# GpSimd program of the edge phases: order of the centring and normalising steps within a pipeline period

A Trainium2 kernel in raw Bass, reviewed for correctness before it was run.

## The reference

~~~python
import numpy as np
import jax
import jax.numpy as jnp
def _softmax(x, axis=-1):
    return jax.nn.softmax(x, axis=axis)
def _gelu(x):
    return jax.nn.gelu(x, approximate=True)
def _silu(x):
    return jax.nn.silu(x)
def _sigmoid(x):
    return jax.nn.sigmoid(x)
def _layernorm(x, axis=-1, eps=1e-05):
    m = jnp.mean(x, axis=axis, keepdims=True)
    v = jnp.var(x, axis=axis, keepdims=True)
    return (x - m) / jnp.sqrt(v + eps)
def _scatter_add(tgt, idx, src, axis=0):
    return tgt.at[idx].add(src)
def _segment_sum(src, seg, n):
    return jax.ops.segment_sum(src, seg, n)
kernel_name = 'mk_gnn_preln_d2_gnn_r64_387b68'
def setup_inputs(seed: int=0):
    np.random.seed(seed)
    _w = jnp.asarray
    def _rec_inputs():
        import jax
        import jax.numpy as jnp
        _gk = jax.random.key(seed)
        x = -0.0005121 + 1.001 * jax.random.normal(jax.random.fold_in(_gk, 1), (100000, 64), jnp.float32)
        src = jax.random.randint(jax.random.fold_in(_gk, 2), (25000,), 0, 100000, jnp.int32)
        dst = jax.random.randint(jax.random.fold_in(_gk, 3), (25000,), 0, 100000, jnp.int32)
        _o = jnp.argsort(dst, stable=True)
        src = src[_o]
        dst = dst[_o]
        edge_attr_64 = -9.77346e-05 + 0.999888 * jax.random.normal(jax.random.fold_in(_gk, 11), (25000, 64), jnp.float32)
        return (x, src, dst, edge_attr_64)
    x, src, dst, edge_attr_64 = _rec_inputs()
    def _L0_gnn_setup():
        import jax, jax.numpy as jnp
        import numpy as np
        N, E, D, H, L = (50000, 12500, 64, 4, 2)
        DH = D // H
        def layer_norm(h, g, b, eps=1e-05):
            mu = h.mean(-1, keepdims=True)
            var = ((h - mu) ** 2).mean(-1, keepdims=True)
            return (h - mu) / jnp.sqrt(var + eps) * g + b
        def exphormer_layer(h, edge_attr, src, dst, p):
            wq, wk, we, wv, wo, bo, g1, be1, w1, b1, w2, b2, g2, be2 = p
            n = h.shape[0]
            Qh = (h @ wq).reshape(n, H, DH)
            Kh = (h @ wk).reshape(n, H, DH)
            Vh = (h @ wv).reshape(n, H, DH)
            Eh = (edge_attr @ we).reshape(-1, H, DH)
            s = jnp.sum(Kh[src] * Qh[dst] * Eh, axis=-1, keepdims=True) / np.sqrt(DH)
            score = jnp.exp(jnp.clip(s, -5.0, 5.0))
            msg = Vh[src] * score
            wV = jax.ops.segment_sum(msg, dst, num_segments=n)
            Z = jax.ops.segment_sum(score, dst, num_segments=n)
            h_attn = (wV / (Z + 1e-06)).reshape(n, D)
            h1 = layer_norm(h + (h_attn @ wo + bo), g1, be1)
            ffn = jax.nn.relu(h1 @ w1 + b1) @ w2 + b2
            return layer_norm(h1 + ffn, g2, be2)
        key = jax.random.key(seed)
        ks = jax.random.split(key, 16)
        s = 1.0 / np.sqrt(D)
        inp = {'x': jax.random.normal(ks[0], (N, D), jnp.float32), 'edge_attr': jax.random.normal(ks[1], (E, D), jnp.float32), 'edge_index': jax.random.randint(ks[2], (2, E), 0, N, jnp.int64), 'WQ': jax.random.normal(ks[3], (L, D, D), jnp.float32) * s, 'WK': jax.random.normal(ks[4], (L, D, D), jnp.float32) * s, 'WE': jax.random.normal(ks[5], (L, D, D), jnp.float32) * s, 'WV': jax.random.normal(ks[6], (L, D, D), jnp.float32) * s, 'WO': jax.random.normal(ks[7], (L, D, D), jnp.float32) * s, 'bO': jnp.zeros((L, D), jnp.float32), 'ln1_g': jnp.ones((L, D), jnp.float32), 'ln1_b': jnp.zeros((L, D), jnp.float32), 'W1': jax.random.normal(ks[8], (L, D, 2 * D), jnp.float32) * s, 'b1': jnp.zeros((L, 2 * D), jnp.float32), 'W2': jax.random.normal(ks[9], (L, 2 * D, D), jnp.float32) * (1.0 / np.sqrt(2 * D)), 'b2': jnp.zeros((L, D), jnp.float32), 'ln2_g': jnp.ones((L, D), jnp.float32), 'ln2_b': jnp.zeros((L, D), jnp.float32)}
        return inp
    _L0_gnn_all = _L0_gnn_setup()
    _L0_gnn_in = {k: v for k, v in _L0_gnn_all.items() if k in ('WQ', 'WK', 'WE', 'WV', 'WO', 'bO', 'ln1_g', 'ln1_b', 'W1', 'b1', 'W2', 'b2', 'ln2_g', 'ln2_b')}
    del _L0_gnn_all
    def _L1_gnn_setup():
        import jax, jax.numpy as jnp
        import numpy as np
        import math
        N_NODES = 100000
        D = 64
        N_EDGES = 20000
        LN_EPS = 1e-05
        key = jax.random.key(seed)
        ks = jax.random.split(key, 8)
        x = jax.random.normal(ks[0], (N_NODES, D), dtype=jnp.float32)
        edge_index = jax.random.randint(ks[1], (2, N_EDGES), 0, N_NODES, dtype=jnp.int64)
        limit = 0.1 * math.sqrt(6.0 / (D + D))
        qk_w = jax.random.uniform(ks[2], (D, D), dtype=jnp.float32, minval=-limit, maxval=limit)
        v_w = jax.random.uniform(ks[3], (D, D), dtype=jnp.float32, minval=-limit, maxval=limit)
        o_w = jax.random.uniform(ks[4], (D, D), dtype=jnp.float32, minval=-limit, maxval=limit)
        qk_b = jnp.zeros((D,), dtype=jnp.float32)
        v_b = jnp.zeros((D,), dtype=jnp.float32)
        o_b = jnp.zeros((D,), dtype=jnp.float32)
        ln_g = jnp.ones((D,), dtype=jnp.float32)
        ln_b = jnp.zeros((D,), dtype=jnp.float32)
        return {'x': x, 'edge_index': edge_index, 'qk_w': qk_w, 'qk_b': qk_b, 'v_w': v_w, 'v_b': v_b, 'o_w': o_w, 'o_b': o_b, 'ln_g': ln_g, 'ln_b': ln_b}
    _L1_gnn_all = _L1_gnn_setup()
    _L1_gnn_in = {k: v for k, v in _L1_gnn_all.items() if k in ('qk_w', 'qk_b', 'v_w', 'v_b', 'o_w', 'o_b', 'ln_g', 'ln_b')}
    del _L1_gnn_all
    return {'x': x, 'src': src, 'dst': dst, 'edge_attr_64': edge_attr_64, 'L0_gnn_WQ': _L0_gnn_in['WQ'], 'L0_gnn_WK': _L0_gnn_in['WK'], 'L0_gnn_WE': _L0_gnn_in['WE'], 'L0_gnn_WV': _L0_gnn_in['WV'], 'L0_gnn_WO': _L0_gnn_in['WO'], 'L0_gnn_bO': _L0_gnn_in['bO'], 'L0_gnn_ln1_g': _L0_gnn_in['ln1_g'], 'L0_gnn_ln1_b': _L0_gnn_in['ln1_b'], 'L0_gnn_W1': _L0_gnn_in['W1'], 'L0_gnn_b1': _L0_gnn_in['b1'], 'L0_gnn_W2': _L0_gnn_in['W2'], 'L0_gnn_b2': _L0_gnn_in['b2'], 'L0_gnn_ln2_g': _L0_gnn_in['ln2_g'], 'L0_gnn_ln2_b': _L0_gnn_in['ln2_b'], 'L1_gnn_qk_w': _L1_gnn_in['qk_w'], 'L1_gnn_qk_b': _L1_gnn_in['qk_b'], 'L1_gnn_v_w': _L1_gnn_in['v_w'], 'L1_gnn_v_b': _L1_gnn_in['v_b'], 'L1_gnn_o_w': _L1_gnn_in['o_w'], 'L1_gnn_o_b': _L1_gnn_in['o_b'], 'L1_gnn_ln_g': _L1_gnn_in['ln_g'], 'L1_gnn_ln_b': _L1_gnn_in['ln_b']}
def reference(x, src, dst, edge_attr_64, L0_gnn_WQ, L0_gnn_WK, L0_gnn_WE, L0_gnn_WV, L0_gnn_WO, L0_gnn_bO, L0_gnn_ln1_g, L0_gnn_ln1_b, L0_gnn_W1, L0_gnn_b1, L0_gnn_W2, L0_gnn_b2, L0_gnn_ln2_g, L0_gnn_ln2_b, L1_gnn_qk_w, L1_gnn_qk_b, L1_gnn_v_w, L1_gnn_v_b, L1_gnn_o_w, L1_gnn_o_b, L1_gnn_ln_g, L1_gnn_ln_b):
    import jax
    import jax.numpy as jnp
    def _L0_gnn_ref(x, edge_attr, edge_index, WQ, WK, WE, WV, WO, bO, ln1_g, ln1_b, W1, b1, W2, b2, ln2_g, ln2_b):
        import jax, jax.numpy as jnp
        import numpy as np
        N, E, D, H, L = (50000, 12500, 64, 4, 2)
        DH = D // H
        def layer_norm(h, g, b, eps=1e-05):
            mu = h.mean(-1, keepdims=True)
            var = ((h - mu) ** 2).mean(-1, keepdims=True)
            return (h - mu) / jnp.sqrt(var + eps) * g + b
        def exphormer_layer(h, edge_attr, src, dst, p):
            wq, wk, we, wv, wo, bo, g1, be1, w1, b1, w2, b2, g2, be2 = p
            n = h.shape[0]
            Qh = (h @ wq).reshape(n, H, DH)
            Kh = (h @ wk).reshape(n, H, DH)
            Vh = (h @ wv).reshape(n, H, DH)
            Eh = (edge_attr @ we).reshape(-1, H, DH)
            s = jnp.sum(Kh[src] * Qh[dst] * Eh, axis=-1, keepdims=True) / np.sqrt(DH)
            score = jnp.exp(jnp.clip(s, -5.0, 5.0))
            msg = Vh[src] * score
            wV = jax.ops.segment_sum(msg, dst, num_segments=n)
            Z = jax.ops.segment_sum(score, dst, num_segments=n)
            h_attn = (wV / (Z + 1e-06)).reshape(n, D)
            h1 = layer_norm(h + (h_attn @ wo + bo), g1, be1)
            ffn = jax.nn.relu(h1 @ w1 + b1) @ w2 + b2
            return layer_norm(h1 + ffn, g2, be2)
        src = edge_index[0]
        dst = edge_index[1]
        h = x
        for l in range(L):
            p = (WQ[l], WK[l], WE[l], WV[l], WO[l], bO[l], ln1_g[l], ln1_b[l], W1[l], b1[l], W2[l], b2[l], ln2_g[l], ln2_b[l])
            h = exphormer_layer(h, edge_attr, src, dst, p)
        return h
    def _L1_gnn_ref(x, edge_index, qk_w, qk_b, v_w, v_b, o_w, o_b, ln_g, ln_b):
        import jax, jax.numpy as jnp
        import numpy as np
        import math
        N_NODES = 100000
        D = 64
        N_EDGES = 20000
        LN_EPS = 1e-05
        n = x.shape[0]
        qk = x @ qk_w.T + qk_b
        v = x @ v_w.T + v_b
        src = edge_index[0]
        dst = edge_index[1]
        scores = jnp.sum(qk[dst] * qk[src], axis=-1) / math.sqrt(v.shape[-1])
        scores = jnp.clip(scores, -5.0, 5.0)
        seg_max = jax.ops.segment_max(scores, dst, num_segments=n)
        e = jnp.exp(scores - seg_max[dst])
        seg_sum = jax.ops.segment_sum(e, dst, num_segments=n)
        attn = e / seg_sum[dst]
        out = jax.ops.segment_sum(attn[:, None] * v[src], dst, num_segments=n)
        out = out @ o_w.T + o_b
        h = out + x
        mu = jnp.mean(h, axis=-1, keepdims=True)
        var = jnp.mean(jnp.square(h - mu), axis=-1, keepdims=True)
        h = (h - mu) * jax.lax.rsqrt(var + LN_EPS)
        return h * ln_g + ln_b
    edge_index = jnp.stack([src, dst])
    h = jnp.maximum(_layernorm(x, axis=-1), 0.0)
    x = x + _L0_gnn_ref(h, edge_attr_64, edge_index, L0_gnn_WQ, L0_gnn_WK, L0_gnn_WE, L0_gnn_WV, L0_gnn_WO, L0_gnn_bO, L0_gnn_ln1_g, L0_gnn_ln1_b, L0_gnn_W1, L0_gnn_b1, L0_gnn_W2, L0_gnn_b2, L0_gnn_ln2_g, L0_gnn_ln2_b)
    h = jnp.maximum(_layernorm(x, axis=-1), 0.0)
    x = x + _L1_gnn_ref(h, edge_index, L1_gnn_qk_w, L1_gnn_qk_b, L1_gnn_v_w, L1_gnn_v_b, L1_gnn_o_w, L1_gnn_o_b, L1_gnn_ln_g, L1_gnn_ln_b)
    return x
_drawn_inputs = setup_inputs
def setup_inputs(seed=0):
    import zlib
    import numpy as np
    out = dict(_drawn_inputs(seed))
    spreads = {'L0_gnn_bO': (0.0, 0.1),
     'L0_gnn_ln1_g': (1.0, 0.2),
     'L0_gnn_ln1_b': (0.0, 0.1),
     'L0_gnn_b1': (0.0, 0.1),
     'L0_gnn_b2': (0.0, 0.1),
     'L0_gnn_ln2_g': (1.0, 0.2),
     'L0_gnn_ln2_b': (0.0, 0.1),
     'L1_gnn_qk_b': (0.0, 0.8),
     'L1_gnn_v_b': (0.0, 0.8),
     'L1_gnn_o_b': (0.0, 0.1),
     'L1_gnn_ln_g': (1.0, 0.2),
     'L1_gnn_ln_b': (0.0, 0.1)}
    factors = {'L1_gnn_qk_w': 8.0, 'L1_gnn_v_w': 8.0, 'L1_gnn_o_w': 8.0}
    for name, (base, spread) in spreads.items():
        noise = np.random.default_rng([zlib.crc32(name.encode()), seed]).standard_normal(out[name].shape)
        drawn = base * np.exp(spread * noise) if base else spread * noise
        out[name] = jnp.asarray(drawn.astype(out[name].dtype))
    for name, factor in factors.items():
        out[name] = (out[name] * factor).astype(out[name].dtype)
    return out
~~~

## The kernel before

This version passed the check below.

Parts that the change does not touch are left out, as marked.

~~~python
import concourse.bass as bass
from concourse import mybir
from contextlib import ExitStack
N, D, E = 100000, 64, 25000
HEADS = (4, 4, 1)
GP = 8
ROWS = 128 * GP
UNITS = -(-N // ROWS)
TAIL = (N - (UNITS - 1) * ROWS) // GP
EP, ET = 125, 200
EUNITS = ET // GP
PW = D + 4
EPS, ZEPS = 1e-5, 1e-6
LN_EXP_SET = 6
FAR = 1 << 20
PHASES = [(kind, layer) for layer in range(3) for kind in ("dense", "edge", "fix")]
RAW = [(k, l) for k, l in PHASES if l != 1 and k != "fix"]
def units(phase):
    return UNITS if phase[0] == "dense" else EUNITS
class Count:
    def __init__(self, sem, phases):
        self.sem, self.base, at = sem, {}, 2
# ... lines 23 to 58 left out
def build(nc, x, src, dst, edge_attr, WQ, WK, WE, WV, WO, bO, ln1_g, ln1_b, W1, b1, W2, b2, ln2_g, ln2_b,
          qk_w, qk_b, v_w, v_b, o_w, o_b, ln_g, ln_b, out):
    f32, i32 = mybir.dt.float32, mybir.dt.int32
    ALU, ACT, AX = mybir.AluOpType, mybir.ActivationFunctionType, mybir.AxisListType
    ctx = ExitStack()
    with ctx:
        ctx.enter_context(nc.allow_non_contiguous_dma(reason="columns of biases, and single edges"))
        def sb(name, shape, dt=f32):
            return ctx.enter_context(nc.sbuf_tensor(name, shape, dt))
        def pb(name, shape):
            return ctx.enter_context(nc.psum_tensor(name, shape, f32))
        def sem(name):
            return ctx.enter_context(nc.semaphore(name))
        def dram(name, shape):
            return nc.dram_tensor(name, shape, f32)
# ... lines 74 to 86 left out
        WKS, WVS, WQS, WES, WOS = (sb(name, [128, n, 128]) for name, n in
# ... lines 88 to 95 left out
        CENTRED = {"bO0": "cb0", "in1": "cb1", "ob": "cb2", "obf": "cbf", "y0": "zb0", "y1": "zb1"}
# ... lines 97 to 117 left out
        X = sb("X", [128, 2, 2 * GP, D])
        XM = sb("XM", [128, 2, 2 * GP, D])
        SQ0 = sb("SQ0", [128, 2, 2 * GP, D])
        N0 = sb("N0", [128, 2, 2 * GP, D])
        HT = sb("HT", [128, 2, 2, 4, 128])
# ... lines 123 to 125 left out
        NT = sb("NT", [128, 2, 512])
        HID = sb("HID", [128, 2, 512])
        ZT = sb("ZT", [128, 2, 4, 128])
        SQ2 = sb("SQ2", [128, 2, GP, D])
        N2 = sb("N2", [128, 2, GP, D])
        NG = sb("NG", [128, GP, D])
        XS = sb("XS", [128, GP, D])
        gain_row = sb("gain_row", [128, D])
        shift_row = sb("shift_row", [128, D])
        OUT = sb("OUT", [128, 2, GP, D])
        X2 = sb("X2", [128, 2, GP, D])
        EA = sb("EA", [128, 2, GP, D])
        EAT = sb("EAT", [128, 2, 4, 128])
        QS = sb("QS", [128, 512])
        PR = sb("PR", [128, 512])
        PR2 = sb("PR2", [128, 512])
        SC = sb("SC", [128, GP * 4])
        PAY = sb("PAY", [128, 2, PW, GP])
        FL = sb("FL", [128, 2, PW, GP])
        S = sb("S", [128, 2, PW, GP])
        SIN = sb("SIN", [128, 2, PW, GP])
        T = sb("T", [128, 2, PW, GP])
        ZR = sb("ZR", [128, 2, 2, 4, GP])
        ATT = sb("ATT", [128, 2, GP, D])
        ATTT = sb("ATTT", [128, 2, 4, 128])
        CB = sb("CB", [128, 2, GP])
        IN = sb("IN", [128, 2, GP])
        st0 = sb("st0", [128, 2, 5, 2 * GP])
        st2 = sb("st2", [128, 2, 4, GP])
        GB = sb("GB", [128, 2, 2 * GP, D])
        IB = sb("IB", [128, 2, 2 * GP], i32)
# ... lines 157 to 166 left out
        DENSE = [("dense", l) for l in range(3)]
        EDGE = [("edge", l) for l in range(3)]
        FIX = [("fix", l) for l in range(3)]
        UPD = DENSE + FIX
        FFN = [p for p in UPD if p[1] < 2]
        BACK = [p for p in UPD if p[1] > 0]
# ... lines 173 to 278 left out
        N_W = 2 * (len(pairs) + len(vectors)) + 1 + 2 * 6 + 1 + 2 * 3 + 2
# ... lines 280 to 327 left out
                    sp.dma_start(X[p, h, 0:GP, :], node_rows(table[ph[1]], u.n, p)).then_inc(ld_x.sems[h], 16)
                else:
                    sp.dma_start(X[:, h, :, :], ends[ph[1]][u.n, :, :, :]).then_inc(ld_x.sems[h], 16)
            def load_n(ph, u):
                if started(load_n, u):
                    return
                p, h = part(ph, u), u.slot
                w(sp, (tpe if ph[0] == "edge" else tp1).before(ph, u))
                if ph[0] == "dense":
                    sp.dma_start(N0[p, h, 0:GP, :], node_rows(normed1, u.n, p)).then_inc(ld_n.sems[h], 16)
                elif ph[0] == "edge":
                    sp.dma_start(N0[:, h, :, :], ends[1][u.n, :, :, :]).then_inc(ld_n.sems[h], 16)
                elif ph[1] == 1:
                    sp.dma_start(N0[:, h, 0:GP, :], ends[1][u.n, :, GP:2 * GP, :]).then_inc(ld_n.sems[h], 16)
                else:
                    sp.dma_start(N0[:, h, 0:GP, :], targets[ph[1]][u.n, :, :, :]).then_inc(ld_n.sems[h], 16)
            def load_r(ph, u):
                p, h = part(ph, u), u.slot
                w(sp, res.before(ph, u))
                if ph[0] == "dense":
                    sp.dma_start(X2[p, h, :, :], node_rows(x if ph[1] == 1 else x1, u.n, p)).then_inc(ld_r.sems[h], 16)
                else:
                    sp.dma_start(X2[:, h, :, :], ends[0 if ph[1] == 1 else 2][u.n, :, GP:2 * GP, :]).then_inc(ld_r.sems[h], 16)
            def load_ea(ph, u):
                if started(load_ea, u):
                    return
                w(sp, tpe.before(ph, u))
                e3 = edge_attr.rearrange("(p t) d -> p t d", t=ET)
                sp.dma_start(EA[0:EP, u.slot, :, :], e3[:, bass.ds(u.n * GP, GP), :]).then_inc(ld_ea.sems[u.slot], 16)
            def load_s(ph, u):
                if started(load_s, u):
                    return
                w(sp, ts.before(ph, u))
                sp.dma_start(SIN[:, u.slot, :, :], sums[ph[1]][u.n, :, :, :]).then_inc(ld_s.sems[u.slot], 16)
            def store_rows(ph, u):
                p, h = part(ph, u), u.slot
                w(sp, last(ph).done(ph, u))
                sp.dma_start(node_rows(result[ph[1]], u.n, p), leaving(ph)[p, h, :, :]).then_inc(st_out.sems[h], 16)
            def store_sums(ph, u):
                w(sp, sw.done(ph, u))
                sp.dma_start(sums[ph[1]][u.n, :, :, :], S[:, u.slot, :, :]).then_inc(st_s.sems[u.slot], 16)
            def store_targets(ph, u):
                w(sp, n0.done(ph, u))
                sp.dma_start(targets[ph[1]][u.n, :, :, :], N0[:, u.slot, GP:2 * GP, :]).then_inc(st_n.sems[u.slot], 16)
            def update(ph):
                end = -1 if ph in FFN else 0
                def body(at):
                    if ph in RAW:
                        for u in at(6 if ph[1] == 2 else 5):
                            load_x(ph, u)
                    else:
                        for u in at(4):
                            load_n(ph, u)
                    if ph in FIX:
                        for u in at(5):
                            load_s(ph, u)
                    if ph in DENSE:
                        for u in at(end):
                            store_rows(ph, u)
                    if ph in BACK:
                        for u in at(end + 2):
                            load_r(ph, u)
                return body
            def edges(ph):
                def body(at):
                    if ph in RAW:
                        for u in at(5):
                            load_x(ph, u)
                        for u in at(1):
                            store_targets(ph, u)
                    for u in at(3):
                        if ph not in RAW:
                            load_n(ph, u)
                        if ph[1] < 2:
                            load_ea(ph, u)
                    for u in at(-1):
                        store_sums(ph, u)
                return body
            def stored(slot, ph):
                for h in range(2):
                    w(sp, slot.done(ph, Unit((units(ph) + 1 - h) // 2 - 1, h)))
            def start_early(ph, *loads):
                for load_ in loads:
                    for k in range(2):
                        load_(ph, Unit(0, k))
                        early.append((load_, k))
            def ahead(ph):
                early.clear()
                l = ph[1]
                if ph[0] == "edge":
                    for h in range(2):
                        sp.wait_ge(ends_out[h], 16 * (l + 1) * ((EUNITS + 1 - h) // 2))
                    read = xm if ph in RAW else tp1
                    sp.wait_ge(read.sem, read.base[ph])
                    start_early(ph, load_x if ph in RAW else load_n)
                    if l < 2:
                        start_early(ph, load_ea)
                if ph[0] == "fix":
                    if ("edge", l) in st_n_phases:
                        stored(st_n, ("edge", l))
                    for k in (EUNITS - 1, EUNITS):
                        w(sp, st_s.before(("edge", l), Unit(0, k)))
                    start_early(ph, load_s)
                    sp.wait_ge(tpe.sem, tpe.base[ph])
                    start_early(ph, load_n)
            def run(ph):
                k = PHASES.index(ph)
                if ph[0] == "fix":
                    stored(st_s, ("edge", ph[1]))
                if ph[0] == "edge":
                    periods(sp, units(ph), -1, 5, edges(ph))
                    stored(st_out, ("dense", ph[1]))
                else:
                    periods(sp, units(ph), -1, 7, update(ph))
                if k + 1 < len(PHASES):
                    ahead(PHASES[k + 1])
                barrier(sp, ph)
            sp.wait_ge(ones_set, 3)
            start_early(PHASES[0], load_x)
            sp.wait_ge(prep, 4)
            for ph in PHASES:
                run(ph)
        @block.gpsimd
        def _(pool):
            for c in owner["pool"]:
                pool.sem_inc(c.sem, 2)
            pool.memset(ident[:, :], 0.0).then_inc(pool_set, 1)
            pool.wait_ge(pool_set, 1)
            pool.affine_select(out=ident[:, :], in_=ident[:, :], compare_op=ALU.not_equal, fill=1.0,
                               base=0, pattern=[[-1, 128]], channel_multiplier=1).then_inc(pool_set, 1)
            pool.wait_ge(idx_ready, 1)
            pool.drain().then_inc(prep, 1)
            def hold(sem_, value):
                pool.wait_ge(sem_, value)
                pool.sem_inc(passed, 1)
            def gather(l):
                before = l * EUNITS
                def fetch(u, h, k, *unit_before):
                    if l or not (isinstance(k, int) and k == 0):
                        hold(ends_out[h], 16 * (k + l * ((EUNITS + 1 - h) // 2)))
                    pool.tensor_copy(IB[:, h, :], gidx[:, bass.ds(u, 1), :].rearrange("p a k -> p (a k)")).then_inc(idx_copied, 1)
                    hold(idx_copied, idx_base[0] + u + 1)
                    for g in range(2 * GP):
                        if g == GP // 2 and unit_before:
                            put(*unit_before)
                        pool.indirect_dma_start(out=GB[:, h, g, :], out_offset=None, in_=table[l][:, :],
                                                in_offset=bass.IndirectOffsetOnAxis(ap=IB[:, h, g:g + 1], axis=0)
                                                ).then_inc(gathered[h], 16)
                def put(u, h, k):
                    hold(gathered[h], 16 * 2 * GP * (k + 1 + l * ((EUNITS + 1 - h) // 2)))
                    pool.dma_start(ends[l][u, :, :, :], GB[:, h, :, :]).then_inc(ends_out[h], 16)
                fetch(0, 0, 0)
                with pool.Fori(0, EUNITS // 2) as i:
                    fetch(2 * i + 1, 1, i, 2 * i, 0, i)
                    fetch(2 * i + 2, 0, i + 1, 2 * i + 1, 1, i)
                put(EUNITS - 1, 0, EUNITS // 2)
                idx_base[0] += EUNITS
                for h in range(2):
                    pool.wait_ge(ends_out[h], 16 * (l + 1) * ((EUNITS + 1 - h) // 2))
            idx_base = [0]
            def scatter(ph):
                def one(i, h):
                    u = Unit(i, h)
                    hold(*ix.done(ph, u))
                    hold(*last(ph).done(ph, u))
                    for g in range(GP):
                        pool.indirect_dma_start(out=result[ph[1]][:, :],
                                                out_offset=bass.IndirectOffsetOnAxis(ap=IB[:, h, g:g + 1], axis=0),
                                                in_=leaving(ph)[:, h, g, :], in_offset=None,
                                                bounds_check=N - 1, oob_is_err=False).then_inc(sc_out.sems[h], 16)
                with pool.Fori(0, EUNITS // 2) as i:
                    one(i, 0)
                    one(i, 1)
                one(EUNITS // 2, 0)
                for h in range(2):
                    pool.wait_ge(sc_out.sems[h], GP * (sc_out.base[ph][h] + 16 * ((EUNITS + 1 - h) // 2)))
            def flags(ph, u):
                hold(*sw.before(ph, u))
                pool.tensor_copy(CB[:, u.slot, :], cont[:, bass.ds(u.n * GP, GP)])
                pool.tensor_copy(IN[:, u.slot, :], inner[:, bass.ds(u.n * GP, GP)]).then_inc(gon.sem, 1)
            def norm_x(ph, u):
                g, h = 2 * GP, u.slot
                hold(*r0.done(ph, u))
                hold(*tpe.before(ph, u))
                hold(*st_n.before(ph, u))
                pool.tensor_tensor(out=N0[:, h, :, :], in0=XM[:, h, :, :],
                                   in1=st0[:, h, 3, :].unsqueeze(2).to_broadcast([128, g, D]), op=ALU.mult
                                   ).then_inc(n0.sem, 1)
            def centre_x(ph, u):
                h = u.slot
                hold(*ld_x.done(ph, u))
                hold(*mn.done(ph, u))
                pool.tensor_tensor(out=XM[:, h, :, :], in0=X[:, h, :, :],
                                   in1=st0[:, h, 4, :].unsqueeze(2).to_broadcast([128, 2 * GP, D]), op=ALU.add
                                   ).then_inc(xm.sem, 1)
            def edges(ph):
                def body(at):
                    for u in at(0):
                        flags(ph, u)
                    if ph in RAW:
                        for u in at(2):
                            norm_x(ph, u)
                        for u in at(3):
                            centre_x(ph, u)
                return body
            pool.wait_ge(prep, 4)
            for ph in PHASES:
                if ph[0] == "dense":
                    gather(ph[1])
                if ph[0] == "edge":
                    periods(pool, EUNITS, 0, 3, edges(ph))
                if ph[0] == "fix":
                    scatter(ph)
                barrier(pool, ph)
        @block.scalar
        def _(act):
            act.add_instruction(mybir.InstLoadActFuncSet(name=nc.get_next_instruction_name(), act_func_set_id=LN_EXP_SET, engine=mybir.EngineType.Activation))
            for c in owner["act"]:
                act.sem_inc(c.sem, 2)
            act.drain().then_inc(prep, 1)
            act.wait_ge(prep, 4)
            def square0(ph, u):
                g = wide[ph]
                w(act, xm.done(ph, u))
                act.activation(SQ0[:, u.slot, 0:g, :], XM[:, u.slot, 0:g, :], ACT.Square).then_inc(sq0.sem, 1)
            def rstd(ph, u, st, g, ss, lg, r):
                h = u.slot
                w(act, ss.done(ph, u))
                act.activation(st[:, h, 2, 0:g], st[:, h, 1, 0:g], ACT.Ln, bias=eps_col, scale=1.0 / D).then_inc(lg.sem, 1)
                w(act, lg.done(ph, u))
                act.activation(st[:, h, 3, 0:g], st[:, h, 2, 0:g], ACT.Exp, scale=-0.5).then_inc(r.sem, 1)
            def square1(ph, u):
                w(act, c1.done(ph, u))
                act.activation(SQ1[:, u.slot, :], psC[u.slot], ACT.Square, bias=shift1(ph)).then_inc(sq1.sem, 1)
            def rstd1(ph, u):
                w(act, var1.done(ph, u))
                act.activation(LG1[:, :], psT[u.slot], ACT.Ln, bias=eps_col).then_inc(lg1.sem, 1)
                w(act, lg1.done(ph, u))
                act.activation(R1[:, u.slot, :], LG1[:, :], ACT.Exp, scale=-0.5).then_inc(r1.sem, 1)
            def hidden(ph, u):
                for q in range(2):
                    w(act, h1[q].done(ph, u))
                    ins = act.activation(HID[:, q, :], psH[q], ACT.Relu, bias=col(f"fb{ph[1]}"), scale=1.0)
                ins.then_inc(hid.sem, 1)
            def turned_out(ph, u):
                h = u.slot
                to = ZT[:, h, :, :].rearrange("p j n -> p (j n)")
                if ph in FFN:
                    w(act, c2.done(ph, u))
                    ins = act.activation(to, psZ, ACT.Identity, bias=col(f"zb{ph[1]}"), scale=1.0)
                else:
                    w(act, n1.done(ph, u))
                    w(act, tz.before(ph, u))
                    ins = act.activation(to, NT[:, h, :], ACT.Identity, bias=col("ls"), scale=col("lg"))
                ins.then_inc(zt.sem, 1)
            def square2(ph, u):
                w(act, tz.done(ph, u))
                act.activation(SQ2[:, u.slot, :, :], rows8(psN), ACT.Square).then_inc(sq2.sem, 1)
            def att_turned(ph, u):
                w(act, tpa.done(ph, u))
                act.activation(ATTT[:, u.slot, :, :].rearrange("p j n -> p (j n)"), psC[u.slot], ACT.Copy).then_inc(attT.sem, 1)
            def update(ph):
                end = -1 if ph in FFN else 0
                def last_layer(at):
                    for u in at(1):
                        square1(ph, u)
                    for u in at(0):
                        turned_out(ph, u)
                    for u in at(3):
                        rstd(ph, u, st0, GP, ss0, lg0, r0)
                    for u in at(1):
                        rstd1(ph, u)
                    for u in at(4):
                        square0(ph, u)
                def body(at):
                    for u in at(end):
                        turned_out(ph, u)
                    for u in at(1):
                        square1(ph, u)
                    if ph in FFN:
                        for u in at(-1):
                            square2(ph, u)
                    if ph in RAW:
                        for u in at(2):
                            rstd(ph, u, st0, GP, ss0, lg0, r0)
                    if ph in FFN:
                        for u in at(0):
                            hidden(ph, u)
                        for u in at(-1):
                            rstd(ph, u, st2, GP, ss2, lg2, r2)
                    for u in at(1):
                        rstd1(ph, u)
                    if ph in FIX:
                        for u in at(2):
                            att_turned(ph, u)
                    if ph in RAW:
                        for u in at(3):
                            square0(ph, u)
                return last_layer if ph == ("dense", 2) else body
            def edges(ph):
                l = ph[1]
                hh = HEADS[l]
                def mean_x(u):
                    w(act, xsum.done(ph, u))
                    act.activation(st0[:, u.slot, 4, :], st0[:, u.slot, 0, :], ACT.Copy, scale=-1.0 / D).then_inc(mn.sem, 1)
                def flags(u):
                    w(act, gon.done(ph, u))
                    w(act, sw.before(ph, u))
                    act.activation(FL[:, u.slot, :, :], IN[:, u.slot, :].unsqueeze(1).to_broadcast([128, PW, GP]),
                                   ACT.Copy).then_inc(fl.sem, 1)
                def queries(u):
                    w(act, mq.done(ph, u))
                    if l < 2:
                        act.activation(QS[:, :], psQ, ACT.Copy).then_inc(qs.sem, 1)
                    else:
                        act.activation(QS[:, :], psQ, ACT.Identity, bias=col("qkb"), scale=1.0).then_inc(qs.sem, 1)
                def weights(u):
                    w(act, cl.done(ph, u))
                    act.activation(PAY[:, u.slot, D:D + hh, :].rearrange("p k g -> p g k"),
                                   SC[:, 0:GP * hh].rearrange("p (g k) -> p g k", k=hh), ACT.Exp).then_inc(ex.sem, 1)
                def ends_turned(u):
                    w(act, tpe.done(ph, u))
                    for k, s_ in ((1, hd), (0, hs)):
                        to = HT[:, u.slot, k, :, :].rearrange("p j n -> p (j n)")
                        if l == 1:
                            act.activation(to, psX[k], ACT.Identity, bias=col("s20"), scale=col("g20")).then_inc(s_.sem, 1)
                        else:
                            act.activation(to, psX[k], ACT.Relu).then_inc(s_.sem, 1)
                    if l < 2:
                        act.activation(EAT[:, u.slot, :, :].rearrange("p j n -> p (j n)"), psX[2], ACT.Copy).then_inc(ea.sem, 1)
                def body(at):
                    for u in at(-1):
                        weights(u)
                    for u in at(0):
                        queries(u)
                    if ph in RAW:
                        for u in at(3):
                            mean_x(u)
                    for u in at(1):
                        ends_turned(u)
                    for u in at(0):
                        flags(u)
                    if ph in RAW:
                        for u in at(2):
                            rstd(ph, u, st0, 2 * GP, ss0, lg0, r0)
                        for u in at(3):
                            square0(ph, u)
                return body
            for ph in PHASES:
                if ph[0] == "edge":
                    periods(act, units(ph), -1, 3, edges(ph))
                else:
                    periods(act, units(ph), -1, 4, update(ph))
                barrier(act, ph)
        @block.vector
        def _(dve):
            for c in owner["dve"]:
                dve.sem_inc(c.sem, 2)
            done = [0]
            def step(ins):
                done[0] += 1
                ins.then_inc(ones_set, 1)
                return done[0]
            def chain(ins):
                step(ins)
                dve.wait_ge(ones_set, done[0])
            for t in (dst_i, src_i):
                dve.memset(t[:, :], FAR if t is dst_i else 0)
            dve.memset(prev_i[:, :], -1)
            dve.memset(next_i[:, :], -1)
            chain(dve.drain())
            for t in (WKS, WVS, WQS, WES, WOS):
                dve.memset(t[:, :, :], 0.0)
            dve.memset(vec[:, :], 0.0)
            chain(dve.drain())
            dve.memset(X[:, :, :, :], 0.0)
            chain(dve.drain())
            for t in (EA, S, N0, X2, PAY):
                dve.memset(t[:, :, :, :], 0.0)
            for t in (zero_f, carryT, *heads):
                dve.memset(t[:, :], 0.0)
            chain(dve.drain())
            dve.memset(eps_col, EPS)
            dve.memset(center[:, :], 0.0)
            chain(dve.drain())
            dve.memset(center[0:64, 0:64], -1.0 / D)
            dve.memset(center[64:128, 64:128], -1.0 / D)
            dve.wait_ge(pool_set, 2)
            chain(dve.drain())
            dve.tensor_scalar(out=mean[:, :], in0=center[:, :], scalar1=-1.0, scalar2=None, op0=ALU.mult)
            chain(dve.drain())
            chain(dve.tensor_tensor(out=center[:, :], in0=center[:, :], in1=ident[:, :], op=ALU.add))
            dve.wait_ge(e_loaded, 64)
            chain(dve.tensor_copy(dst_f[:, :], dst_i[:, :]))
            dve.tensor_copy(shift_f[:, 1:ET], dst_f[:, 0:ET - 1])
            dve.tensor_copy(shift_f[:, 0:1], prev_i[:, :])
            chain(dve.drain())
            chain(dve.tensor_tensor(out=cont[:, :], in0=dst_f[:, :], in1=shift_f[:, :], op=ALU.is_equal))
            chain(dve.tensor_tensor_scan(out=head[:, :], data0=cont[:, :], data1=zero_f[:, :], initial=1.0,
                                         op0=ALU.mult, op1=ALU.add))
            dve.tensor_copy(through[:, :], head[:, ET - 1:ET].to_broadcast([128, PW]))
            dve.memset(cont[:, 0:1], 0.0)
            chain(dve.drain())
            chain(dve.tensor_copy(inner[:, :], cont[:, :]))
# ... lines 732 to 1162 left out
_INS = ['x', 'src', 'dst', 'edge_attr_64', 'L0_gnn_WQ', 'L0_gnn_WK', 'L0_gnn_WE', 'L0_gnn_WV', 'L0_gnn_WO', 'L0_gnn_bO',
        'L0_gnn_ln1_g', 'L0_gnn_ln1_b', 'L0_gnn_W1', 'L0_gnn_b1', 'L0_gnn_W2', 'L0_gnn_b2', 'L0_gnn_ln2_g', 'L0_gnn_ln2_b',
        'L1_gnn_qk_w', 'L1_gnn_qk_b', 'L1_gnn_v_w', 'L1_gnn_v_b', 'L1_gnn_o_w', 'L1_gnn_o_b', 'L1_gnn_ln_g', 'L1_gnn_ln_b']
def kernel(**inputs):
# ... lines 1167 to 1172 left out
    for name in _INS:
        a = _np.ascontiguousarray(inputs[name])
        arrays[f"in_{name}_dram"] = a
        args.append(nc.dram_tensor(f"in_{name}_dram", a.shape, _mybir.dt.from_np(a.dtype), kind="ExternalInput").ap())
    args.append(nc.dram_tensor("out_0_dram", (N, D), _mybir.dt.float32, kind="ExternalOutput").ap())
# ... lines 1178 to 1181 left out
~~~

## The change

In the edge phases that start from raw node rows, GpSimd subtracts the mean from a unit's gathered rows and, one period later, scales the centred rows by the reciprocal standard deviation. The change issues the centring of unit t+3 before the normalising of unit t+2 in each period. The mean of the later unit is ready before the deviation of the earlier one, so ScalarE should get its squares sooner and GpSimd should wait less. Arithmetic, buffers and semaphores stay the same.

~~~diff
--- before.py
+++ after.py
@@ -524,12 +524,12 @@
                 def body(at):
                     for u in at(0):
                         flags(ph, u)
                     if ph in RAW:
+                        for u in at(3):
+                            centre_x(ph, u)
                         for u in at(2):
                             norm_x(ph, u)
-                        for u in at(3):
-                            centre_x(ph, u)
                 return body
             pool.wait_ge(prep, 4)
             for ph in PHASES:
                 if ph[0] == "dense":
~~~

## The check

The check is the build for the chip, then a run in the instruction-level simulator with its race detector on. The run must end, and the outputs must be finite and agree with the reference within bounds. The ways it can end:

A. it passes
B. a data race: two accesses to the same memory (SBUF, PSUM or DRAM) that nothing orders, a PSUM bank conflict among them
C. a semaphore race: a wait that different increments can meet, or an increment or clear that is not ordered with a wait and can change what the wait sees
D. deadlock or hang: instructions wait on each other for ever, whether the build finds the cycle, the simulator stops, or the run times out
E. NaN or inf turns up in an output or on the way
F. wrong values: finite, but they differ from the reference by more than the check allows
G. a read of memory that was never written or still holds another tile's data, or an access out of bounds
H. the build refuses the kernel: no space, an operand or instruction that the hardware rules do not allow, or a check of the builder such as low-precision accumulation
I. the chip stops the program with an error

## The review, before the run

Only GpSimd's program order in `("edge", 0)` and `("edge", 2)` changes. The call sites suggest that `at(k)` in period t yields unit t+k. A period was flags(t), norm(t+2), centre(t+3). It is now flags(t), centre(t+3), norm(t+2).

**Deadlock.** centre(t+3) waits for `ld_x.done` and `mn.done`.
- ScalarE runs `mean_x` of t+3 in period t, after weights(t-1) and queries(t), and before `ends_turned` of t+1 and `rstd` of t+2.
- queries(t) needs the PE product of unit t, hence `norm_x` of t from GpSimd period t-2.
- At the end of period t-1, ScalarE's square0(t+2) needs centre(t+2), also already issued.
- `load_x` of t+3 runs on SP in period t-2. It should need only centre(t+1), which frees the X slot.
- norm(t+2) waits for r0(t+2), tpe(t) and the target store of unit t. None of these needs a later GpSimd step.

No cycle appears. The prologue (centre 0; then centre 1, norm 0; and so on) and the tail drop units consistently.

**Counts.** `xm.sem` and `n0.sem` each still get one increment per unit, in unit order. `passed` gets the same total. No wait value moves.

**N0.** `norm_x` still holds `tpe.before` and `st_n.before`, so the readers of unit u-2 have finished. Safe.

**st0.** Row 3 is rewritten by rstd(u+2). That comes after ScalarE's `ends_turned` of u, which waited for tpe(u), and tpe(u) needs n0(u). Row 4 is rewritten by mean_x(u+2), which needs the X load that follows xm(u). Both safe.

**XM, write then read.** norm(u) holds `r0.done`, which follows square0(u) and therefore `xm.done` of u. Safe. Within a period, centre(t+3) and norm(t+2) use opposite slots.

**XM, read then overwrite.** This place deserves the least trust. norm(t+2) reads slot t%2, and centre(t+4) overwrites that slot one period later. `centre_x` has no wait on `n0`; it holds only `ld_x.done` and `mn.done`. The old order supplied the missing edge:
1. centre(t+4) followed norm(t+3), which held r0(t+3). ScalarE issues that after `ends_turned` of t+2, which waited for tpe(t+2) and so for n0(t+2).
2. mn(t+4) followed square0(t+3), which waited for xm(t+3). centre(t+3) stood behind norm(t+2) in the GpSimd queue.

Both edges vanish. Take t=0. Unit 2's norm is issued in period 0, after centre(3). In period 1 come flags(1) and centre(4), which writes slot 0 again. mn(4) now requires square0(3), rstd(2), weights(0) and queries(1). xm(3) no longer implies norm(2), and r0(2) precedes norm(2). `ends_turned` of 2 comes after `mean_x` of 4 on ScalarE. `hold(*sw.before(ph, u))` in flags(1) concerns an older unit. The X load of 4 needs only xm(2).

What remains is GpSimd's own program order. The Trainium skill's GPSIMD Engine Reference says that completion does not hold back the next Pool instruction. Each core serves its own partitions in order, so the values on the chip are likely right, but a detector that wants a semaphore edge would object. The setup code puts `chain(dve.drain())` between the read of `center` for `mean` and the overwrite of `center`. That is a pure same-engine read-then-write hazard, which suggests that such pairs must be ordered.

One thing could rescue the change. If PE issues the transposes of t+2 before the query product of t+1, queries(t+1) implies n0(t+2). That part of the code is left out. ScalarE takes `queries` before `ends_turned`, which hints at the opposite order on PE.

**Numerics, shapes, initialisation.** Operands are identical. Every XM slot is centred before it is normalised.

Chances: A 0.42, B 0.47, C 0.02, D 0.05, E 0.01, F 0.01, G 0.01, H 0.01, I 0.00.

Forecast: B

## The result

The version failed with a data race.

~~~text
RaceCondition: Single-core race (core 0)
WRITE(XM) without proper synchronization with prior op READ(XM) which is Pool instruction #461, but this WRITE is only synchronized with Pool instructions through #460.
Prior Instruction I-1445 :  PL TensorTensor out=[dt.float32@N0_set:[[2048, 128], [1, 1024]]] in=[dt.float32@XM_set:[[2048, 128], [1, 1024]], dt.float32@st0_set+48:[[160, 128], [1, 16], [0, 64]]] op=AluOpType.mult  update:S[n0]++1
Current Instruction I-1450 :  PL TensorTensor out=[dt.float32@XM_set:[[2048, 128], [1, 1024]]] in=[dt.float32@X_set:[[2048, 128], [1, 1024]], dt.float32@st0_set+64:[[160, 128], [1, 16], [0, 64]]] op=AluOpType.add  update:S[xm]++1
~~~

## The repair

A later version passed the same check. Against the failing version:

~~~diff
--- before.py
+++ after.py
@@ -511,18 +511,19 @@
                 hold(*tpe.before(ph, u))
                 hold(*st_n.before(ph, u))
                 pool.tensor_tensor(out=N0[:, h, :, :], in0=XM[:, h, :, :],
                                    in1=st0[:, h, 3, :].unsqueeze(2).to_broadcast([128, g, D]), op=ALU.mult
                                    ).then_inc(n0.sem, 1)
             def centre_x(ph, u):
                 h = u.slot
                 hold(*ld_x.done(ph, u))
                 hold(*mn.done(ph, u))
+                hold(*n0.before(ph, u))
                 pool.tensor_tensor(out=XM[:, h, :, :], in0=X[:, h, :, :],
                                    in1=st0[:, h, 4, :].unsqueeze(2).to_broadcast([128, 2 * GP, D]), op=ALU.add
                                    ).then_inc(xm.sem, 1)
             def edges(ph):
                 def body(at):
                     for u in at(0):
                         flags(ph, u)
                     if ph in RAW:
                         for u in at(3):
~~~

## Why

**The fault.** In an edge phase of `RAW`, `norm_x` reads `XM[:, h, :, :]` and `centre_x` writes it two units later, in the same slot. After the change the reported write ran with no semaphore path from the read. The waits in `centre_x` were only these two:

`hold(*ld_x.done(ph, u))`
`hold(*mn.done(ph, u))`

Neither names `n0`, the semaphore that `norm_x` raises. The ordering used to follow from where the two steps stood in the GpSimd program.

**Which pair.** In the message the read is the multiply that updates `n0`, and the write is the add that updates `xm`. XM appears without an offset in both. The `st0` offsets are 48 and 64, rows 3 and 4 of slot 0, since a row holds 16 values and slot 1 would add 80. So both instructions use slot 0.

The names I-1445 and I-1450 leave room for four instructions between them. The two holds of `centre_x` make four, at one wait and one `sem_inc` each. In the steady state `flags` would add its own hold and two copies.

The only slot-0 pair without `flags` between is therefore norm of unit 0 and centre of unit 2, in the lead-in to the loop. This count assumes one number per wait and per `sem_inc`, and that `periods`, which is left out, omits absent units.

**Why the old order was covered.** Call the period that serves `flags` of unit t period t.
- The old GpSimd order was: centre 0; norm 0, centre 1; norm 1, centre 2.
- Centre 2 holds `mn` of unit 2. ScalarE issues that `mean_x` in period -1, after `square0` of unit 1 in period -2, which waited for `xm` of unit 1.
- Centre 1 stood behind norm 0 in the GpSimd queue, so knowledge of centre 1 covered norm 0.
- Norm 1 also held `r0` of unit 1, which ScalarE issues after `ends_turned` of unit 0, and that waits for `tpe` of unit 0.

**Why the new order is not.** It is: centre 0; centre 1, norm 0; centre 2, norm 1. The path through `mn` still reaches centre 1, but norm 0 now comes just after it. The message says the read is Pool instruction #461 and the write is synchronised "through #460". That is one short, as this order predicts if #460 is centre 1.

The second path is gone too, because centre 2 now precedes norm 1. `ends_turned` of unit 0 stands after `mean_x` of unit 2 in ScalarE's program. SP issues `load_x` of unit 2 in period -3, before `store_targets` of unit 0 in period -1.

**The repair.** One line does all the work:

`hold(*n0.before(ph, u))`

`before` is used elsewhere as a wait for the previous user of the slot, so centre of unit u now waits for norm of unit u-2. That instruction is the reader of XM, and the increment is attached to it. The edge is real, so this cures the missing order rather than hiding it.

It creates no cycle. Norm of u-2 is earlier in GpSimd's program, and nothing that it waits for needs centre of u. The later version passed with the new order kept. Going back to the old order is also enough, as the version before the change shows.

**Not settled.** The message does not name the phase; `("edge", 0)` and `("edge", 2)` both run this code. The definitions of `done`, `before` and `periods` are left out and are read here from their uses. Whether #460 counts only instructions such as centre 1, or waits and increments as well, is not shown.

## On a chip

Harm on a chip looks unlikely, but no chip run is shown. The Trainium skill's GPSIMD Engine Reference says each core serves its own 16 partitions of every instruction and starts the next after finishing its share, and here both instructions cover all 128 partitions of XM, so a core overwrites only what it read itself. The page's stale-read warning concerns partitions that a different core wrote, and it does not settle this write after a read.

## The review in hindsight

The forecast was right, and so was the cause. The deciding step was to take XM's slot through its next overwrite: "`centre_x` has no wait on `n0`; it holds only `ld_x.done` and `mn.done`", followed by two indirect paths that the old order had supplied. The message's #460 against #461 fits the second of them, through `xm`.

One gap left the review less sure than it could have been. For this hazard it worked only the steady state at t=0 and left a rescue open: "If PE issues the transposes of t+2 before the query product of t+1, queries(t+1) implies n0(t+2)."

The lead-in closes that without the PE code. In period -1, when `mean_x` of unit 2 runs, `at(0)` and `at(-1)` have no unit yet, so ScalarE has issued no `queries` and no `weights` of this phase. Centre of unit 2 then has no such path to norm of unit 0. By the count of instruction names, that is the pair the checker reported.

## What to carry to other kernels

When two steps of one engine are swapped in a pipelined loop, list for each buffer which semaphore path carried every read to the next overwrite, including paths that held only because one step stood behind another in the queue. Program order on the engine did not satisfy this race detector; it asked for a semaphore path from the reading instruction or from a later compute instruction in that engine's queue, or for an explicit drain between the two. Trace the lead-in as well as the steady state, since waits of stages that have not started yet cannot supply an edge. A wait in the writer for the reader's own increment states the edge directly instead of leaving it to the order of the queue; check its count, and check that the reader still stands earlier in that queue, or the engine waits for itself.
